# A change to a kernel

A Trainium2 kernel in raw Bass. Each change is traced through the code before it is run; then its result is given, and at the end why.

## The inputs

From the reference program:

~~~python
kernel_name = 'mk_gnn_preln_d2_gnn_r64_6399ad'
_drawn_inputs = setup_inputs
def setup_inputs(seed: int=0):
    np.random.seed(seed)
    _w = jnp.asarray
    def _rec_inputs():
        import jax
        import jax.numpy as jnp
        _gk = jax.random.key(seed)
        x = -0.0008691 + 1 * jax.random.normal(jax.random.fold_in(_gk, 1), (100000, 128), jnp.float32)
        _s = jax.random.randint(jax.random.fold_in(_gk, 2), (12500,), 0, 100000, jnp.int32)
        _d = jax.random.randint(jax.random.fold_in(_gk, 3), (12500,), 0, 100000, jnp.int32)
        _loop = jnp.arange(100000, dtype=jnp.int32)
        src = jnp.concatenate([_s, _d, _loop])
        dst = jnp.concatenate([_d, _s, _loop])
        _o = jnp.argsort(dst, stable=True)
        src = src[_o]
        dst = dst[_o]
        return (x, src, dst)
    x, src, dst = _rec_inputs()
    def _L0_gnn_setup():
        import jax, jax.numpy as jnp
        import numpy as np
        N = 10000
        E = 10000
        D_IN = 128
        D_OUT = 128
        key = jax.random.key(seed)
        k1, k2, k3, k4, k5, k6 = jax.random.split(key, 6)
        x = jax.random.normal(k1, (N, D_IN), dtype=jnp.float32)
        edge_index = jax.random.randint(k2, (2, E), 0, N, dtype=jnp.int64)
        s = 1.0 / np.sqrt(D_IN)
        W_self = jax.random.uniform(k3, (D_OUT, D_IN), jnp.float32, -s, s)
        b_self = jax.random.uniform(k4, (D_OUT,), jnp.float32, -s, s)
        W_neigh = jax.random.uniform(k5, (D_OUT, D_IN), jnp.float32, -s, s)
        b_neigh = jax.random.uniform(k6, (D_OUT,), jnp.float32, -s, s)
        return {'x': x, 'edge_index': edge_index, 'W_self': W_self, 'b_self': b_self, 'W_neigh': W_neigh, 'b_neigh': b_neigh}
    _L0_gnn_all = _L0_gnn_setup()
    _L0_gnn_in = {k: v for k, v in _L0_gnn_all.items() if k in ('W_self', 'b_self', 'W_neigh', 'b_neigh')}
    del _L0_gnn_all
    def _L1_gnn_setup():
        import jax, jax.numpy as jnp
        import numpy as np
        N_NODES = 100000
        N_EDGES = 9375
        D_FEAT = 128
        key = jax.random.key(seed)
        k1, k2 = jax.random.split(key)
        x = jax.random.normal(k1, (N_NODES, D_FEAT), dtype=jnp.float32)
        edge_index = jax.random.randint(k2, (2, N_EDGES), 0, N_NODES, dtype=jnp.int64)
        return {'x': x, 'edge_index': edge_index}
    _L1_gnn_all = _L1_gnn_setup()
    _L1_gnn_in = {k: v for k, v in _L1_gnn_all.items() if k in ()}
    del _L1_gnn_all
    return {'x': x, 'src': src, 'dst': dst, 'L0_gnn_W_self': _L0_gnn_in['W_self'], 'L0_gnn_b_self': _L0_gnn_in['b_self'], 'L0_gnn_W_neigh': _L0_gnn_in['W_neigh'], 'L0_gnn_b_neigh': _L0_gnn_in['b_neigh']}
def setup_inputs(seed=0):
    import zlib
    import numpy as np
    out = dict(_drawn_inputs(seed))
    spreads = {}
    factors = {}
    for name, (base, spread) in spreads.items():
        noise = np.random.default_rng([zlib.crc32(name.encode()), seed]).standard_normal(out[name].shape)
        drawn = base * np.exp(spread * noise) if base else spread * noise
        out[name] = jnp.asarray(drawn.astype(out[name].dtype))
    for name, factor in factors.items():
        out[name] = (out[name] * factor).astype(out[name].dtype)
    return out
~~~

## The kernel

This version passes the check below. Parts that the changes do not touch are left out, as marked.

~~~python
from contextlib import ExitStack
import concourse.bass as bass
from concourse import mybir
f32 = mybir.dt.float32
bf16 = mybir.dt.bfloat16
i32 = mybir.dt.int32
ALU = mybir.AluOpType
ACT = mybir.ActivationFunctionType
AX = mybir.AxisListType
P = 128
D = 128
BT = 8
GT = 4
PAIRS = BT // 2
ROWS = BT + PAIRS
DRAWS = 3
ROWS1 = BT + DRAWS
HALF = 32
XW = 132
SLOTS = 64
RING = (10, 8)
EARLY = 6
HR = (2, 4)
HT = 5
BANKS = 5
LOT = (5, 4)
LAG = (3, 2)
# ... lines 28 to 33 stand in the diff
SHIFT_AHEAD = 2
START_AHEAD = (1, 1, 1, 1, 2, 2, 2, 3, 3, 3)
EPS = 1e-5
SHIFT = 17
SAMPLE = 8
WIN = 208
LOOKED = 200
def padded_sizes(n, e):
    nodes = -(-n // (BT * P)) * (BT * P)
    edges = -(-e // P) * P
    assert edges - e <= nodes - n
    return nodes, edges, edges - e
def window_sizes(edges):
    per = -(-edges // (SAMPLE * P))
    return per, -(-(SAMPLE * P * per + WIN) // WIN) * WIN
def gnn(nc, x, src, dst, w_self, b_self, w_neigh, b_neigh, samples, pairs, out, loops):
    N, E = x.shape[0], src.shape[0]
    assert N < 1 << SHIFT and N % (BT * P) == 0 and dst.shape[0] == E + 1
    NB = N // (BT * P)
    NT = NB * BT
    ITERS = [(NB - GATHER_AHEAD - 1) // r for r in RING]
    ER = P
    EC = E // ER
    assert ER * EC == E
    TP = 112
    TB = NT // TP
    assert TP * TB == NT
    PER, REACH = window_sizes(E)
    LAST_SAMPLE = float(P * PER - 1)
    GROUP_BLOCKS = TP // BT
    COLS = GROUP_BLOCKS * PAIRS
    CHECKS = 8
    CUTS = (0, 6, 12)
    PRODUCTS = ((0, 1), (1, 2), (0, 2), (1, 0), (2, 1), (2, 0))
    LOOKUPS = (range(0, 2), range(2, TB))
    BEGIN = {2: 3, 3: 17, 4: 31, 5: 45, 6: 59}
    assert all(BEGIN[g] + 13 <= (GROUP_BLOCKS * g // LOT[0] - 1) * LOT[0] + LOT[0] - 1 - GATHER_AHEAD for g in BEGIN)
    RUNS_AT = 74
    MASK_AT, MOVE_AT, JOIN_AT = 73, 76, 84
    COUNT_AT, SUM_AT = 87, 90
    NO_LINK = float(1 << 26)
    TOP = float(P << SHIFT)
    NG = N // P
    def first(i, n):
        return isinstance(i, int) and i < n
    def place(l, turn, off):
        return turn * RING[l] + off, off % RING[l], turn + off // RING[l] + 1
    def landed(l, s, turn, off):
        before = 16 * PAIRS * len(range(s, NB, RING[0])) if l else 0
        return before + 16 * (PAIRS, DRAWS)[l] * place(l, turn, off)[2]
    def there(l, turn, off):
        return not isinstance(turn, int) or 0 <= turn * RING[l] + off < NB
    def due(k, ahead):
        return [i for i in range(NB) if i - min(ahead, (START_AHEAD + (ahead,) * NB)[i]) == k]
    def together(turn, off):
        if not there(1, turn, off):
            return 0
# ... lines 91 to 98 stand in the diff
        if l == 0:
            for off in range(-GATHER_AHEAD, NB + LAG[0]):
                step(0, off)
            return
        for off in range(-GATHER_AHEAD, RING[l]):
            step(0, off)
        with eng.Fori(1, ITERS[l]) as turn:
            for off in range(RING[l]):
                step(turn, off)
        for off in range(ITERS[l] * RING[l], NB + LAG[0]):
            step(0, off)
    def stores_before(l, turn, off):
        return turn * (RING[l] // HR[l]) + off // HR[l]
    def group_of(i):
        return min(i, NB - 1) // GROUP_BLOCKS
    def joins_at(k):
        return 1 if k == 2 else next((g for g in BEGIN if BEGIN[g] + 11 == k), None)
    def table_parts(table, banks):
        for k, (n0, n1) in enumerate(((0, 4 * GROUP_BLOCKS), (4 * GROUP_BLOCKS, NB))):
            for a in range(2):
                q = slice(SLOTS * a, SLOTS * a + SLOTS)
                yield (table[q, :, n0:n1].rearrange("p j n -> p n j"),
                       banks[k][q, 0:BT * (n1 - n0)].rearrange("p (n a j) -> p n a j", a=2, j=PAIRS)[:, :, a, :])
    def either(eng, fast, general):
        eng.wait_ge(s_flag, 1)
        with eng.If(eng.value_load(flag[0:1, 0:1], min_val=0, max_val=1)):
            fast()
        with eng.Else():
            general()
    x1_table = nc.dram_tensor("x1_table", (N, XW), f32, kind="Internal").ap()
    sum_out = nc.dram_tensor("sum_out", (N, XW), f32, kind="Internal").ap()
    sum_in = nc.dram_tensor("sum_in", (N, XW), f32, kind="Internal").ap()
    ctx = ExitStack()
    with ctx:
        def sb(name, shape, dt=f32):
            return ctx.enter_context(nc.sbuf_tensor(name, shape, dt))
        def ps(name, shape):
            return ctx.enter_context(nc.psum_tensor(name, shape, f32))
        def sem(name):
            return ctx.enter_context(nc.semaphore(name))
        ident = sb("ident", [P, P])
        ones = sb("ones", [P, P])
        halves = sb("halves", [P, 2], bf16)
        iota_n = sb("iota_n", [P, P])
        eps = sb("eps", [P, 1])
        wraw = sb("wraw", [P, 2, D])
        wsT = sb("wsT", [P, D])
        wnT = sb("wnT", [P, D])
        brow = sb("brow", [1, 2, D])
        bsum = sb("bsum", [1, 2, D])
        bpart = sb("bpart", [1, 3, GT, D], bf16)
        bias3 = sb("bias3", [P, GT * D], bf16)
        ones3 = sb("ones3", [P, P], bf16)
        parts1 = sb("parts1", [P, BT], bf16)
        es = sb("es", [ER, EC], i32)
        ed = sb("ed", [ER, EC], i32)
        S8 = sb("S8", [P, PER + 1], i32)
        S8f = sb("S8f", [P, PER + 1])
        next8 = sb("next8", [P, 1])
        start = sb("start", [TP, TB])
        end = sb("end", [TP, TB])
        cnt_in = sb("cnt_in", [TP, TB])
        seen = sb("seen", [TP, PER])
        ptr_f = sb("ptr_f", [TP, TB])
        ptr_i = sb("ptr_i", [TP, TB], i32)
        win = sb("win", [TP, TB, 2 * WIN], i32)
        mark = sb("mark", [TP, 3, LOOKED])
        wd = sb("wd", [TP, LOOKED])
        codes = sb("codes", [TP, TB, SLOTS])
        codes2 = sb("codes2", [TP, 2, SLOTS])
        codeT = sb("codeT", [P, PAIRS, GROUP_BLOCKS], i32)
        decoded = sb("decoded", [P, 4, PAIRS, GROUP_BLOCKS], i32)
        picked = sb("picked", [P, 3, PAIRS, GROUP_BLOCKS])
        fillrow = sb("fillrow", [P, PAIRS, NB])
        iota_2 = sb("iota_2", [P, PAIRS, P])
        dli = sb("dli", [TP, TB, SLOTS], i32)
        upto = sb("upto", [TP, TB, SLOTS])
# ... lines 176 to 180 left out
        SRC = sb("SRC", [P, PAIRS, NB + max(LOT)], i32)
        DL = sb("DL", [P, PAIRS, NB])
        DISL = sb("DISL", [P, PAIRS, NB])
        held = sb("held", [P, 3, PAIRS, NB])
        moved = sb("moved", [P, 3, PAIRS, NB])
        joint = sb("joint", [P, 2, NB])
        DL1 = sb("DL1", [P, PAIRS, NB])
        SRC1 = sb("SRC1", [P, DRAWS, NB + max(LOT)], i32)
        SLOT = ROWS * XW
        X = sb("X", [P, max(RING), SLOT])
        late = X[:, EARLY:max(RING), :].rearrange("p s c -> p (s c)")
        assert 3 * EC + 3 * NT <= (max(RING) - EARLY) * SLOT
# ... lines 193 to 195 left out
        IDX = sb("IDX", [P, max(RING), PAIRS], i32)
        ST = sb("ST", [P, max(RING), ROWS, 3])
        sd = sb("sd", [P, max(RING), ROWS])
        rstd = sb("rstd", [P, max(RING), ROWS])
        scale = sb("scale", [P, max(RING), ROWS])
        factor = sb("factor", [P, max(RING), ROWS])
        shift = sb("shift", [P, max(RING), ROWS])
        KEPT = (ROWS, DRAWS)
# ... lines 204 to 230 left out
        def got(s):
            return X[:, s, BT * XW:ROWS * XW].rearrange("p (k d) -> p k d", k=PAIRS)
# ... lines 233 to 273 left out
        s_part = sem("digit_cut")
# ... lines 275 to 278 left out
        s_found = sem("sample_rows_found")
# ... lines 280 to 283 left out
        s_facts = sem("edge_facts_ready")
        s_digits = sem("digits_ready")
# ... lines 286 to 303 left out
        x_loaded = [sem(f"x_loaded{s}") for s in range(max(RING))]
        gathered = [sem(f"gathered{s}") for s in range(max(RING))]
        stored = [[sem(f"stored{l}_{s}") for s in range(HR[l])] for l in range(2)]
        idx_staged = [sem(f"idx_staged{l}") for l in range(2)]
        idx_seen = [sem(f"idx_seen{l}") for l in range(2)]
# ... lines 309 to 314 left out
        row_scaled = sem("last_row_scaled")
        row_ready = sem("last_row_ready")
# ... lines 317 to 344 left out
        def _(sp):
# ... lines 346 to 364 left out
            def step(l, turn, off):
                old = off - LAG[l]
                if not there(l, turn, old):
# ... lines 368 to 373 left out
                if there(l, turn, old + RING[l]):
                    load(l, turn, old + RING[l])
                store(l, turn, old)
            for s in range(EARLY):
# ... lines 378 to 383 left out
            sp.wait_ge(s_found, 2)
            sp.wait_ge(s_facts, 2)
            sp.wait_ge(s_digits, 2 * len(CUTS))
            for s in range(EARLY, RING[0]):
# ... lines 388 to 399 left out
            for s in range(HR[0]):
                sp.wait_ge(stored[0][s], 16 * len(range(s, NB, HR[0])))
            def fast():
                for s in range(RING[1]):
                    load(1, 0, s)
                schedule(1, sp, lambda turn, off: step(1, turn, off))
                for s in range(HR[1]):
                    sp.wait_ge(stored[1][s], 16 * len(range(s, NB, HR[1])))
            def general():
                sp.wait_ge(g_clean, 1)
                for k, table in enumerate((sum_out, sum_in)):
                    with sp.Fori(0, NB) as i:
                        sp.dma_start(table[bass.ds(i * (BT * P), BT * P), :].rearrange("(p j) d -> p (j d)", p=P),
                                     g_zero).then_inc(g_zeroed, 16)
                    sp.wait_ge(g_zeroed, 16 * NB * (k + 1))
                for r, source, sums, target, w in ((2, x, sum_out, x1_table, XW), (4, x1_table, sum_in, out, D)):
                    sp.wait_ge(gs["put"][r - 1], 16 * EC)
                    def tile(n, r0):
                        v = D if r == 2 else XW
                        if not first(n, 1):
                            sp.wait_ge(gs["put"][r], 16 * n)
                        sp.dma_start(g_rows[:, 0:v], source[bass.ds(r0, P), 0:v]).then_inc(gs["got"][r], 16)
                        sp.dma_start(g_own, sums[bass.ds(r0, P), :]).then_inc(gs["got"][r], 16)
                        sp.dma_start(g_in, sum_in[bass.ds(r0, P), :]).then_inc(gs["got"][r], 16)
                        sp.wait_ge(gs["new"][r], n + 1)
                        sp.dma_start(target[bass.ds(r0, P), :], g_y[:, 0:w]).then_inc(gs["put"][r], 16)
                    tile(0, 0)
                    with sp.Fori(1, NG) as n:
                        tile(n, n * P)
                    sp.wait_ge(gs["put"][r], 16 * NG)
            either(sp, fast, general)
        @block.gpsimd
        def _(pool):
            nc.gpsimd.iota(starts, pattern=[[P, NT]], base=0, channel_multiplier=0,
                           allow_small_or_imprecise_dtypes=True).then_inc(s_const, 1)
            nc.gpsimd.iota(start[:, :], pattern=[[P * TP, TB]], base=0, channel_multiplier=P,
                           allow_small_or_imprecise_dtypes=True).then_inc(s_const, 1)
            nc.gpsimd.iota(S8f[:, PER:PER + 1], pattern=[[0, 1]], base=0, channel_multiplier=PER,
                           allow_small_or_imprecise_dtypes=True).then_inc(s_const, 1)
            nc.gpsimd.memset(ident[:, :], 0.0).then_inc(s_const, 1)
            pool.wait_ge(s_const, 4)
            nc.gpsimd.affine_select(out=ident[:, :], in_=ident[:, :], compare_op=ALU.not_equal, fill=1.0,
                                    base=0, pattern=[[-1, P]], channel_multiplier=1).then_inc(s_const, 1)
            nc.gpsimd.iota(iota_n[:, :], pattern=[[1, P]], base=0, channel_multiplier=0,
                           allow_small_or_imprecise_dtypes=True).then_inc(s_const, 1)
            nc.gpsimd.iota(fillrow[:, :, :], pattern=[[2, PAIRS], [BT * P, NB]], base=0, channel_multiplier=BT,
                           allow_small_or_imprecise_dtypes=True).then_inc(s_const, 1)
            def window(b):
                nc.gpsimd.indirect_dma_start(
                    win[:, b, :], None, pairs.rearrange("(r c) -> r c", c=2 * WIN),
                    bass.IndirectOffsetOnAxis(ap=ptr_i[:, b:b + 1], axis=1)).then_inc(s_win[b], 16)
            pool.wait_ge(s_ptr, 1)
            for b in LOOKUPS[0]:
                window(b)
            pool.wait_ge(s_ptr, len(LOOKUPS))
            for b in range(len(LOOKUPS[0]), TB):
                window(b)
            nc.gpsimd.iota(iota_2[:, 0:DRAWS, :], pattern=[[0, DRAWS], [1, P]], base=0, channel_multiplier=0,
                           allow_small_or_imprecise_dtypes=True).then_inc(s_const, 1)
            nc.gpsimd.iota(iota_2[:, DRAWS:PAIRS, :], pattern=[[0, 1], [1, P]], base=P, channel_multiplier=0,
                           allow_small_or_imprecise_dtypes=True).then_inc(s_const, 1)
            pool.wait_ge(s_pad, 1)
            def stage(l, turn, off):
                i, s, _ = place(l, turn, off)
                n = min(LOT[l], NB - i) if isinstance(i, int) else LOT[l]
                if not first(i, RING[l]):
                    pool.wait_ge(st_ready[l], i - RING[l] + LOT[l])
                    pool.sem_inc(idx_seen[l], 1)
                if l == 0:
                    pool.wait_ge(s_tab, group_of(i + n - 1) + 1)
                    pool.sem_inc(idx_seen[l], 1)
                nc.gpsimd.tensor_copy(IDX[:, s:s + n, 0:(PAIRS, DRAWS)[l]],
                                      (SRC, SRC1)[l][:, :, bass.ds(i, n)].rearrange("p k b -> p b k")
                                      ).then_inc(idx_staged[l], 1)
            def may_gather(l, turn, off):
                i, s, _ = place(l, turn, off)
                if not first(i, RING[l]):
                    pool.wait_ge(h_ready[l], 2 * (i - RING[l]) + 2)
                    pool.sem_inc(idx_seen[l], 1)
# ... lines 479 to 486 stand in the diff
            def last_row1(turn, off):
                i, s, _ = place(1, turn, off)
                r = ROWS1 - 1
                pool.wait_ge(norm_ready[1], lots(turn, off))
                pool.sem_inc(idx_seen[1], 1)
                if not first(i, HR[1]):
                    pool.wait_ge(agg_ready, i - HR[1] + 1)
                    pool.sem_inc(idx_seen[1], 1)
                h = H[1][:, off % HR[1], DRAWS - 1, :]
                nc.gpsimd.tensor_scalar(h, row(1, s, r), scale[:, s, r:r + 1], shift[:, s, r:r + 1],
                                        ALU.mult, ALU.add).then_inc(row_scaled, 1)
                pool.wait_ge(row_scaled, pool_rows(turn, off))
                pool.sem_inc(idx_seen[1], 1)
                nc.gpsimd.tensor_scalar(h, h, 0.0, None, ALU.max).then_inc(row_ready, 1)
            def last_row(turn, off):
                i, s, _ = place(0, turn, off)
                r = ROWS - 1
                pool.wait_ge(norm_ready[0], i + 1)
                pool.sem_inc(idx_seen[0], 1)
                if not first(i, HR[0]):
                    pool.wait_ge(aT_ps, i - HR[0] + 1)
                    pool.sem_inc(idx_seen[0], 1)
# ... lines 509 to 515 stand in the diff
                i, s, _ = place(1, turn, off)
                for k in range(n):
                    _, q, uses = place(1, turn, off + k)
                    pool.wait_ge(x_loaded[q], (uses + len(range(q, NB, RING[0]))) * 16)
                    pool.sem_inc(idx_seen[1], 1)
                    pool.wait_ge(gathered[q], landed(1, q, turn, off + k))
                    pool.sem_inc(idx_seen[1], 1)
                if not first(i, RING[1]):
                    pool.wait_ge(scale_made, lots(turn, off) - RING[1] // 2)
                    pool.sem_inc(idx_seen[1], 1)
                of_own = X[:, s:s + n, 0:BT * XW].rearrange("p n (j d) -> p n j d", j=BT)[:, :, :, D]
                of_got = X[:, s:s + n, BT * XW:ROWS * XW].rearrange("p n (k d) -> p n k d", k=PAIRS)[:, :, 0:DRAWS, D]
                nc.gpsimd.tensor_tensor(factor[:, s:s + n, 0:BT], of_own, of_own, ALU.mult)
                nc.gpsimd.tensor_tensor(factor[:, s:s + n, BT:ROWS1], of_got,
# ... lines 530 to 536 stand in the diff
                        pool.wait_ge(s_tab1, 2)
                        pool.sem_inc(idx_seen[1], 1)
                    factors(turn, off + 2, together(turn, off + 2))
                if l == 1 and there(l, turn, off + 1) and by_pool(off + 1):
                    last_row1(turn, off + 1)
                gathers(l, turn, off + GATHER_AHEAD)
            def gathers(l, turn, off):
                i, s, _ = place(l, turn, off)
                if there(l, turn, off + 1) and (off + 1) % LOT[l] == 0 and not (first(turn, 1) and off < 0):
                    stage(l, turn, off + 1)
                if not there(l, turn, off):
                    return
                may_gather(l, turn, off)
                table, w = ((x, D), (x1_table, XW))[l]
                for k in range((PAIRS, DRAWS)[l]):
                    nc.gpsimd.indirect_dma_start(
                        got(s)[:, k, 0:w], None, table,
                        bass.IndirectOffsetOnAxis(ap=IDX[:, s, k:k + 1], axis=0)).then_inc(gathered[s], 16)
            stage(0, 0, 0)
            schedule(0, pool, lambda turn, off: step(0, turn, off))
            def fast():
                for s in range(HR[0]):
                    pool.wait_ge(stored[0][s], 16 * len(range(s, NB, HR[0])))
                pool.wait_ge(s_tab1, 1)
                stage(1, 0, 0)
                schedule(1, pool, lambda turn, off: step(1, turn, off))
            def general():
                pool.wait_ge(g_zeroed, 16 * 2 * NB)
                for r, table, sums in ((0, x, sum_out), (1, None, sum_in), (3, x1_table, sum_in)):
                    if r == 3:
                        pool.wait_ge(gs["put"][2], 16 * NG)
                    def lot(c):
                        pool.wait_ge(gs["idx"][r], c + 1)
                        pool.sem_inc(idx_seen[0], 1)
                        if table is not None:
                            w = D if r == 0 else XW
                            nc.gpsimd.indirect_dma_start(
                                g_rows[0:ER, 0:w], None, table,
                                bass.IndirectOffsetOnAxis(ap=g_idx[0:ER, 1:2], axis=0)).then_inc(gs["got"][r], 16)
                        if not first(c, 1):
                            pool.wait_ge(gs["put"][r], 16 * c)
                            pool.sem_inc(idx_seen[0], 1)
                        nc.gpsimd.indirect_dma_start(
                            g_acc[0:ER, :], None, sums,
                            bass.IndirectOffsetOnAxis(ap=g_idx[0:ER, 0:1], axis=0)).then_inc(gs["old"][r], 16)
                        pool.wait_ge(gs["new"][r], c + 1)
                        pool.sem_inc(idx_seen[0], 1)
                        nc.gpsimd.indirect_dma_start(
                            sums, bass.IndirectOffsetOnAxis(ap=g_idx[0:ER, 0:1], axis=0),
                            g_new[0:ER, :], None).then_inc(gs["put"][r], 16)
                    lot(0)
                    with pool.Fori(1, EC) as c:
                        lot(c)
                    pool.wait_ge(gs["put"][r], 16 * EC)
            either(pool, fast, general)
        @block.scalar
        def _(act):
            def digit(n):
                act.wait_ge(s_part, n + 1)
                nc.scalar.activation(digits[:, n // 3, n % 3, 0:EC], part[:, n % 2, :], ACT.Copy, bias=1.0
                                     ).then_inc(s_digits, 1)
            def take_codes(g):
                act.wait_ge(s_codeT, g + 1)
                if g > 0:
                    act.wait_ge(s_tab, g)
                for a in range(2):
                    q = slice(SLOTS * a, SLOTS * a + SLOTS)
                    last = nc.scalar.activation(codeT[q, :, :].rearrange("p j n -> p n j"),
                                                turned(g)[q, :].rearrange("p (n a j) -> p n a j", a=2, j=PAIRS)[:, :, a, :],
                                                ACT.Copy, bias=TOP, scale=-1.0)
                last.then_inc(s_coded, 1)
            act.wait_ge(s_wT, 2)
            nc.scalar.copy(wsT[:, :], p_O[2][:, 0:D])
            nc.scalar.copy(wnT[:, :], p_O[2][:, D:2 * D]).then_inc(s_wcopied, 1)
            digit(0)
            digit(1)
            take_codes(0)
            for n in range(2, 2 * len(CUTS)):
                digit(n)
            def root0(turn, off):
                i, s, _ = place(0, turn, off)
                act.wait_ge(st_ready[0], i + 1)
                nc.scalar.activation(sd[:, s, :], ST[:, s, :, 2], ACT.Sqrt, bias=eps[:, 0:1], scale=1.0 / D
                                     ).then_inc(sd_ready[0], 1)
            def roots1(turn, off, n):
                i, s, _ = place(1, turn, off)
                act.wait_ge(st_ready[1], i + n)
                nc.scalar.activation(sd[:, s:s + n, 0:ROWS1], ST[:, s:s + n, 0:ROWS1, 2], ACT.Sqrt, bias=eps[:, 0:1],
                                     scale=1.0 / D).then_inc(sd_ready[1], 1)
            def normalise(l, turn, off, rows):
                i, s, _ = place(l, turn, off)
                y = off % HR[l]
                if rows[0] == 0:
                    act.wait_ge(norm_ready[l], lots(turn, off) if l else i + 1)
                    if not first(i, HR[l]):
                        act.wait_ge((aT_ps, agg_ready)[l], i - HR[l] + 1)
                        if l == 1:
                            act.wait_ge(y_ready, i - HR[1] + 1)
                if l == 1 and first(i, HR[1]) and i == HR[1] - 1:
                    act.wait_ge(s_disT, 2)
                for r in rows:
                    if l == 0:
                        o = H[0][:, y, r, :]
                    elif r >= BT:
                        o = H[1][:, y, r - BT, :]
                    else:
                        o = outs1[y][r % 2][:, P * (r // 2):P * (r // 2) + P]
                    last = nc.scalar.activation(o, row(l, s, r), ACT.Relu,
                                                bias=shift[:, s, r:r + 1], scale=scale[:, s, r:r + 1])
                    if r == BT - 1 or r == rows[-1] and r > BT:
                        last.then_inc(h_ready[l], 1)
            def spill_h(turn, off, g):
                i, _, _ = place(0, turn, off)
                act.wait_ge(hT_ps, 2 * i + g + 1)
                if not first(i, HT):
                    act.wait_ge(prod_ready[g], i - HT + 1)
                nc.scalar.copy(hT[:, off % HT, g, :], p_T[g][:, :]).then_inc(hT_sb, 1)
            def spill_a(turn, off, g):
                i, _, _ = place(0, turn, off)
                act.wait_ge(aT_ps, i + 1)
                nc.scalar.copy(aT[:, off % 2, g, :], p_T[g][:, :]).then_inc(aT_sb, 1)
            def dis(turn, off):
                i, _, _ = place(0, turn, off)
                act.wait_ge(counts_read, i + 1)
                if not first(i, HR[0]):
                    act.wait_ge(stored[0][off % HR[0]], stores_before(0, turn, off) * 16)
                nc.scalar.activation(made(0, off % HR[0])[:, :, D].rearrange("p (g j) -> p g j", g=2),
                                     rc[:, off % HT, :].rearrange("p (j g) -> p g j", g=2), ACT.Sqrt
                                     ).then_inc(dis_ready, 1)
            def step0(turn, off):
                starting = off < len(START_AHEAD)
                if not starting:
                    for i in due(off, ROOT_AHEAD):
                        root0(turn, i)
                if there(0, turn, off):
                    spill_h(turn, off, 0)
                    spill_h(turn, off, 1)
                if there(0, turn, off - 3):
                    dis(turn, off - 3)
                if starting:
                    for i in due(off, ROOT_AHEAD):
                        root0(turn, i)
                if there(0, turn, off + 1):
                    normalise(0, turn, off + 1, range(0, MID if joins_at(off) is None else CODES_AFTER))
                if joins_at(off) is not None:
                    take_codes(joins_at(off))
                    normalise(0, turn, off + 1, range(CODES_AFTER, MID))
                if off == RUNS_AT + 4:
                    act.wait_ge(s_runs, 1)
                    nc.scalar.activation(roots[:, :, :], upto[:, :, :], ACT.Sqrt, bias=ones[0:TP, 0:1]).then_inc(s_roots, 1)
                if there(0, turn, off):
# ... lines 688 to 694 stand in the diff
                if together(turn, off + 2):
                    roots1(turn, off + 2, together(turn, off + 2))
                if there(1, turn, off + 1):
                    normalise(1, turn, off + 1, range(MID1, ROWS1 - by_pool(off + 1)))
            schedule(0, act, step0)
            act.wait_ge(s_disT, 1)
            for o, i in table_parts(DISL, banks_dis):
                last = nc.scalar.copy(o, i)
            last.then_inc(s_disl, 1)
            def fast():
                act.wait_ge(s_disl, 1)
                for to, of, j in moves():
                    act.dma_start(moved[to, 2, slot_of(of), :], DISL[of, j, :]).then_inc(s_moved, 16)
                schedule(1, act, step1)
            def general():
                for r, n in ((0, EC), (2, NG), (3, EC)):
                    def root_of(c):
                        act.wait_ge(gs["var"][r], c + 1)
                        nc.scalar.activation(g_sd, g_mv[:, 1:2], ACT.Sqrt, bias=eps[:, 0:1]).then_inc(gs["sd"][r], 1)
                        if r == 2:
                            act.wait_ge(gs["diag"][r], c + 1)
                            nc.scalar.activation(g_c[:, 2:3], g_c[:, 1:2], ACT.Sqrt).then_inc(gs["keys"][r], 1)
                    root_of(0)
                    with act.Fori(1, n) as c:
                        root_of(c)
            either(act, fast, general)
        @block.tensor
        def _(pe):
            def turn_codes(g):
                pe.wait_ge(s_codes, g + 1)
                if g > 0:
                    pe.wait_ge(s_coded, g)
                nc.tensor.transpose(turned(g), codes2[:, :, :].rearrange("p a b -> p (a b)"), ident[0:TP, 0:TP]
                                    ).then_inc(s_codeT, 1)
            pe.wait_ge(s_const, 5)
            pe.wait_ge(s_w, 64)
            nc.tensor.transpose(p_O[2][:, 0:D], wraw[:, 0, :], ident[:, :]).then_inc(s_wT, 1)
            nc.tensor.transpose(p_O[2][:, D:2 * D], wraw[:, 1, :], ident[:, :]).then_inc(s_wT, 1)
            pe.wait_ge(s_hot, 1)
            for b in range(TB):
                last = nc.tensor.matmul(found(b), hot[:, TP * b:TP * b + TP], S8f[:, :], start=True, stop=True)
                if b in (LOOKUPS[0][-1], TB - 1):
                    last.then_inc(s_found, 1)
            turn_codes(0)
            pe.wait_ge(s_facts, 2)
            pe.wait_ge(s_digits, 2 * len(CUTS))
            pairs_of = [(facts[:, 0, :], None), (facts[:, 1, :], facts[:, 2, :])]
            pairs_of += [(digits[:, 0, f, :], digits[:, 1, g, :]) for f, g in PRODUCTS]
            for m, (left, right) in enumerate(pairs_of):
                for c in range(0, PADDED, P):
                    other = ones3[:, :] if right is None else right[:, c:c + P]
                    last = nc.tensor.matmul(product(m), left[:, c:c + P], other, start=(c == 0), stop=(c == PADDED - P))
            last.then_inc(s_prod, 1)
            pe.wait_ge(s_wcopied, 1)
            pe.wait_ge(s_bias, 48)
            def transpose_h(turn, off, g):
                i, _, _ = place(0, turn, off)
                if not first(i, 1):
                    pe.wait_ge(aT_sb, 2 * i + g - 1)
                for j in range(GT):
                    last = nc.tensor.matmul(p_T[g][:, P * j:P * j + P], H[0][:, off % HR[0], GT * g + j, :], ident[:, :],
                                            start=(j == 0), stop=False, is_transpose=True, skip_group_check=True)
                last.then_inc(hT_ps, 1)
            def aggregate(turn, off):
# ... lines 759 to 765 stand in the diff
                if not first(i, 1):
                    pe.wait_ge(counts_read, i)
                if joins is not None:
                    turn_codes(joins)
                if off == SUM_AT:
                    pe.wait_ge(s_sums, 1)
                    nc.tensor.matmul(p_c[0:1, TP:TP + 2 * CHECKS], ones[:, 0:1], checks[:, :, :].rearrange("p a b -> p (a b)"),
                                     start=True, stop=True).then_inc(s_total, 1)
                for j in range(GT):
                    for g in range(2):
                        q = slice(SLOTS * g, SLOTS * g + SLOTS)
                        nc.tensor.matmul(p_T[g][:, P * j:P * j + P], H[0][q, p, BT + j, :], SEL[0][q, p, j, :],
                                         start=False, stop=(j == GT - 1), skip_group_check=True)
                if joins is not None:
                    pe.wait_ge(s_coded, joins + 1)
                if off == SUM_AT:
                    pe.wait_ge(s_total_read, 1)
                for j in range(PAIRS):
                    c = 2 * j
                    nc.tensor.matmul(p_c[:, c:c + 2], SEL_high[:, p, j, :, 1], halves[:, :], start=(j == 0), stop=False,
                                     skip_group_check=True)
                last = nc.tensor.matmul(p_c[:, 0:BT], ones3[:, :], parts1[:, :], start=False, stop=True,
                                        skip_group_check=True)
                last.then_inc(aT_ps, 1)
            def neighbours(turn, off, g):
                i, _, _ = place(0, turn, off)
                back, used = divmod(g + 1, 2)
                if not first(i, 3 - back):
                    pe.wait_ge(prod_used[used], i - 2 + back)
                if off == 1 and g == 1:
                    pe.wait_ge(s_prod_read, 1)
                pe.wait_ge(aT_sb, 2 * i + g + 1)
                for j in range(GT):
                    c = slice(P * j, P * j + P)
                    last = nc.tensor.matmul(out0(off, g)[:, c], aT[:, off % 2, g, c], wnT[:, :],
                                            start=(j == 0), stop=False, skip_group_check=True)
                last.then_inc(n_ready[g], 1)
            def selves(turn, off, g):
                i, _, _ = place(0, turn, off)
                pe.wait_ge(n_scaled[g], i + 1)
                nc.tensor.matmul(out0(off, g)[:, :], ones3[:, :], bias3[:, :], start=False, stop=False,
                                 skip_group_check=True)
                for j in range(GT):
                    c = slice(P * j, P * j + P)
                    last = nc.tensor.matmul(out0(off, g)[:, c], hT[:, off % HT, g, c], wsT[:, :],
                                            start=False, stop=(j == GT - 1), skip_group_check=True)
                last.then_inc(prod_ready[g], 1)
            def step0(turn, off):
                this, last, before = (there(0, turn, off - k) for k in range(3))
                if this:
                    pe.wait_ge(h_ready[0], 2 * place(0, turn, off)[0] + 1)
                    transpose_h(turn, off, 0)
                    transpose_h(turn, off, 1)
                if last:
                    neighbours(turn, off - 1, 0)
                if before:
                    selves(turn, off - 2, 0)
                if this:
                    aggregate(turn, off)
                if last:
                    neighbours(turn, off - 1, 1)
                if off == NB:
                    pe.wait_ge(s_dis2, 1)
                    pe.wait_ge(prod_used[1], NB - 2)
                    pe.wait_ge(counts_read, NB)
                    for b in range(TB):
                        c = TP * (b % 4)
                        turned_dis = nc.tensor.transpose(banks_dis[b // 4][:, c:c + TP],
                                                         dis2[:, b, :, :].rearrange("p a b -> p (a b)"), ident[0:TP, 0:TP])
                    turned_dis.then_inc(s_disT, 1)
                if before:
                    selves(turn, off - 2, 1)
            def step1(turn, off):
                i, _, _ = place(1, turn, off)
                this, last = there(1, turn, off), there(1, turn, off - 1)
                if this:
                    if by_pool(off):
                        pe.wait_ge(row_ready, pool_rows(turn, off))
# ... lines 844 to 869 left out
            def general():
                for g in range(2):
                    pe.wait_ge(prod_used[g], NB)
# ... lines 873 to 904 left out
        def _(dve):
# ... lines 906 to 917 left out
            V.memset(of_edges[:, :, EC:PADDED], 0.0).then_inc(s_facts, 1)
# ... lines 919 to 927 left out
            def point(n):
                c = slice(LOOKUPS[n][0], LOOKUPS[n][-1] + 1)
                dve.wait_ge(s_found, n + 1)
# ... lines 931 to 942 left out
            def cut_digit(n):
                e, k = divmod(n, len(CUTS))
                if n >= 2:
                    dve.wait_ge(s_digits, n - 1)
                V.tensor_scalar(part[:, n % 2, :], (es, ed)[e][:, :], CUTS[k], 63, ALU.arith_shift_right,
                                ALU.bitwise_and).then_inc(s_part, 1)
            def compare_edges():
                V.tensor_tensor(facts[:, 0, 0:EC], ed[:, :], en[:, :], ALU.is_gt)
                V.tensor_tensor(facts[:, 1, 0:EC], ed[:, :], en[:, :], ALU.not_equal)
                V.tensor_tensor(facts[:, 2, 0:EC], ed[:, :], es[:, :], ALU.is_equal).then_inc(s_facts, 1)
# ... lines 953 to 993 left out
            def hold_links():
# ... lines 995 to 997 left out
                V.tensor_tensor(held[:, 1, :, :], SRC[:, :, 0:NB], held[:, 2, :, :], ALU.mult).then_inc(s_held, 1)
            def join_links(part_of):
# ... lines 1000 to 1007 left out
                if part_of == 1:
# ... lines 1009 to 1012 left out
                    V.tensor_tensor(SRC1[:, :, 0:NB], moved[:, 1, 0:DRAWS, :], held[:, 2, 0:DRAWS, :], ALU.add
# ... lines 1014 to 1144 left out
            V.memset(SRC1[:, :, NB:], 0)
            V.memset(SRC[:, :, NB:], 0).then_inc(s_pad, 1)
            for n in range(3, 2 * len(CUTS)):
# ... lines 1148 to 1160 left out
            def stats(l, turn, off):
                i, s, uses = place(l, turn, off)
                if l == 1:
                    uses = uses + len(range(s, NB, RING[0]))
                dve.wait_ge(x_loaded[s], uses * 16)
                for r in range(0, ROWS, 2):
# ... lines 1167 to 1228 left out
            def finish1(turn, off, g):
                i, s, _ = place(1, turn, off)
                y = off % HR[1]
                if g == 0:
                    if first(i, HR[1]):
                        for k in range(HR[0]):
                            dve.wait_ge(stored[0][k], 16 * len(range(k, NB, HR[0])))
# ... lines 1236 to 1242 left out
            def step0(turn, off):
                this, last, before = (there(0, turn, off - k) for k in range(1, 4))
# ... lines 1245 to 1264 left out
                if there(0, turn, off + 1):
# ... lines 1266 to 1271 left out
            def step1(turn, off):
                if there(1, turn, off + 3):
                    stats(1, turn, off + 3)
                n = together(turn, off + 2)
                if there(1, turn, off - 2):
# ... lines 1277 to 1279 left out
                if there(1, turn, off + 1):
# ... lines 1281 to 1284 left out
                if there(1, turn, off - 2):
# ... lines 1286 to 1291 left out
            def general():
# ... lines 1293 to 1310 left out
                def norm(r, c, rows, by):
                    V_ = slice(0, rows)
                    then(V.bn_stats(g_st[V_, :], g_rows[V_, 0:D]))
                    dve.sem_inc(g_clean, 1)
# ... lines 1315 to 1340 left out
                def tile(r, n):
# ... lines 1342 to 1350 left out
                    dve.sem_inc(gs["msg"][r], 1)
# ... lines 1352 to 1410 left out
~~~

## The check

Each version is built for the chip and then run in the instruction-level simulator with its race detector on. The run must end, and the outputs must be finite and agree with the reference within bounds. A version can fail by a data race, a semaphore race, a deadlock, NaN or inf, wrong values, a read of memory that it has not written, or a refusal by the build. The simulator fills memory that was never written with NaN and refuses most reads of bytes that still belong to an earlier tile.

## Change 1, to the kernel above

~~~diff
--- before.py
+++ after.py
@@ -28,6 +28,7 @@
 MID = 8
 MID1 = 6
 CODES_AFTER = 3
+FIRST_ROWS = 6
 GATHER_AHEAD = 6
 STATS_AHEAD = 4
 ROOT_AHEAD = 3
@@ -91,8 +92,10 @@
         return 1 if first(place(1, turn, off)[0], 2) else 2 * (off % 2 == 0)
     def by_pool(off):
         return off % 2 == 1
+    def own_rows(i):
+        return len(range(FIRST_ROWS, i + 1))
     def pool_rows(turn, off):
-        return NB + turn * (RING[1] // 2) + (off + 1) // 2
+        return own_rows(NB - 1) + turn * (RING[1] // 2) + (off + 1) // 2
     def lots(turn, off):
         return 1 if first(place(1, turn, off)[0], 1) else turn * (RING[1] // 2) + off // 2 + 2
     def schedule(l, eng, step):
@@ -479,8 +482,12 @@
                     if l == 1 and by_pool(off):
                         pool.wait_ge(row_ready, pool_rows(turn, off) - RING[1] // 2)
                         pool.sem_inc(idx_seen[1], 1)
-                    if l == 0:
-                        pool.wait_ge(row_ready, i - RING[0] + 1)
+                    if l == 0 and own_rows(i - RING[0]):
+                        pool.wait_ge(row_ready, own_rows(i - RING[0]))
+                        pool.sem_inc(idx_seen[0], 1)
+                if l == 0 and i == EARLY:
+                    for done, times in ((s_found, 2), (s_facts, 2), (s_digits, 2 * len(CUTS))):
+                        pool.wait_ge(done, times)
                         pool.sem_inc(idx_seen[0], 1)
                 pool.wait_ge(idx_staged[l], turn * (RING[l] // LOT[l]) + off // LOT[l] + 1)
                 pool.sem_inc(idx_seen[l], 1)
@@ -509,7 +516,7 @@
                 h = H[0][:, off % HR[0], r, :]
                 nc.gpsimd.tensor_scalar(h, row(0, s, r), scale[:, s, r:r + 1], shift[:, s, r:r + 1],
                                         ALU.mult, ALU.add).then_inc(row_scaled, 1)
-                pool.wait_ge(row_scaled, i + 1)
+                pool.wait_ge(row_scaled, own_rows(i))
                 pool.sem_inc(idx_seen[0], 1)
                 nc.gpsimd.tensor_scalar(h, h, 0.0, None, ALU.max).then_inc(row_ready, 1)
             def factors(turn, off, n):
@@ -530,7 +537,7 @@
                                         moved[:, 2, 0:DRAWS, bass.ds(i, n)].rearrange("p k b -> p b k"), ALU.mult
                                         ).then_inc(factored, 1)
             def step(l, turn, off):
-                if l == 0 and there(l, turn, off + 1):
+                if l == 0 and there(l, turn, off + 1) and own_rows(off + 1):
                     last_row(turn, off + 1)
                 if l == 1 and together(turn, off + 2):
                     if first(place(1, turn, off + 2)[0], 1):
@@ -688,7 +695,7 @@
                     spill_a(turn, off, 0)
                     spill_a(turn, off, 1)
                 if there(0, turn, off + 1):
-                    normalise(0, turn, off + 1, range(MID, ROWS - 1))
+                    normalise(0, turn, off + 1, range(MID, ROWS if not own_rows(off + 1) else ROWS - 1))
             def step1(turn, off):
                 if there(1, turn, off + 1):
                     normalise(1, turn, off + 1, range(0, MID1))
@@ -759,7 +766,8 @@
                 i, _, _ = place(0, turn, off)
                 p = off % HR[0]
                 pe.wait_ge(h_ready[0], 2 * i + 2)
-                pe.wait_ge(row_ready, i + 1)
+                if own_rows(i):
+                    pe.wait_ge(row_ready, own_rows(i))
                 pe.wait_ge(sel_ready[0], i + 1)
                 pe.wait_ge(hT_sb, 2 * i + 2)
                 joins = joins_at(off)
~~~

### Trace

1. The diff, hunk by hunk.
 - Constant `FIRST_ROWS = 6`.
 - New `own_rows(i)`; `pool_rows` starts from `own_rows(NB - 1)` instead of `NB`. Touches the targets of `row_scaled` and `row_ready`.
 - `may_gather`: the `row_ready` target for layer 0 changes; at `i == EARLY` three waits (`s_found`, `s_facts`, `s_digits`) are added before gathers into X.
 - `last_row`: the `row_scaled` target becomes `own_rows(i)`.
 - Pool `step`: `last_row` runs only where `own_rows(off + 1)` is nonzero.
 - ACT `step0`: the second `normalise` covers `range(MID, ROWS)` for early blocks, so row 11 of H[0].
 - PE `aggregate`: `row_ready` wait becomes conditional, target `own_rows(i)`.

2. Constants. 100000 nodes pad to a multiple of 1024, so NB = 98, and NT = 784. `own_rows(i)` is the length of `range(6, i + 1)`: 0 for i = 0..5, 1 at i = 6, 11 at i = 16, 92 at i = 97. For layer 0, `schedule` passes turn 0 and Python integers from -6 to 100, so every argument of `own_rows` is an integer, and the range never meets a register. `i == EARLY` is behind `l == 0`.

3. Do the Pool counts agree? `last_row` runs for blocks 6..97, 92 times, each with one `row_scaled` and one `row_ready`. Block 6 waits `row_scaled` for 1, block 97 for 92. In layer 1 the Pool takes odd offsets: off 1 gives `pool_rows` = 92 + 0 + 1 = 93, off 3 gives 94, off 7 gives 96, turn 1 off 1 gives 92 + 4 + 1 = 97. `last_row1` waits that value on `row_scaled`, and PE `step1` waits it on `row_ready`. The base of 92 matches what layer 0 leaves. The reuse wait `pool_rows(turn, off) - RING[1] // 2` at turn 1 off 1 gives 93, the row of layer 1 block 1, eight blocks earlier. Counts agree.

4. PE side. Block 0: `own_rows` 0, no `row_ready` wait; what orders row 11 of H[0] before `H[0][q, p, BT + j, :]` with j = 3? PE waits `h_ready[0]` at 2*i + 2 = 2. In `normalise`, the increments sit at `r == BT - 1`, row 7, and at `r == rows[-1] and r > BT`. With rows 8..11 the latter is at r = 11 once; row 8 is not above BT. So the second increment is on the instruction that writes row 11. The Trainium skill's page on PSUM says engine-attached updates fire on completion and the ScalarE queue is strict FIFO, so rows 8..10 are earlier. Block 6: rows 8..10, increment at 10, and PE also waits `row_ready` for 1. Block 97: `row_ready` for 92. All covered.

5. The split at joins: with `joins_at(2) = 1`, off = 2 prepares block 3 in `range(0, 3)`, then `range(3, 8)`, then the last call of `range(8, 12)`. Increments: none at row 2 (not above BT), one at row 7, one at row 11. Two per block still.

6. Is H[0]'s two-slot reuse safe when the writer changes? Block 2's row 11 on ACT overwrites block 0's: the call with `rows[0] == 0` has already waited `aT_ps` for 2 - 2 + 1 = 1 on the same queue. At the handover, block 6 (slot 0) is written by Pool after block 4 by ACT. Pool waits `aT_ps` for 6 - 2 + 1 = 5, which says the aggregate of block 4 completed, and that aggregate waited `h_ready` 10, ACT's row 11 of block 4. Block 7 against block 5: `aT_ps` 6. Write after write and write after read are both ordered.

7. Inputs of ACT's row 11: `row(0, s, 11)`, `scale[:, s, 11:12]`, `shift[:, s, 11:12]`. ACT waited `norm_ready[0]` for i + 1 in the first call, the same level that `last_row` used. A Relu activation with per-partition pointer scale and bias is the form already used for rows 8..10, and SBUF operands are legal on ScalarE. Numerically it is max(scale*x + shift, 0), the same as the two Pool instructions.

8. Gather slot reuse. Block 10 into slot 0 must follow every read of block 0's row 11. `h_ready[0]` target is 2*(10 - 10) + 2 = 2, which now includes row 11. Block 15 over block 5: 12, likewise. Block 16 over block 6: `own_rows(6)` = 1, so `row_ready` ≥ 1. Block 97 over block 87: 82, the 82nd `last_row`. DVE statistics of the old block are ordered before `norm_ready`, hence before those ACT rows.

9. The removed early `last_row` calls also held Pool at `norm_ready` 1..6. What did that protect? Slots 6..9 of X are `late`, shared by setup arrays. Pool's gather of block 6 happens in step off = 0, and previously followed the wait for `norm_ready` 2. Now it could run ahead while the setup still reads. The new waits at i = 6 are `s_found` 2, `s_facts` 2, `s_digits` 6, exactly the ones SP makes before loading `range(EARLY, RING[0])`. SP writes up to BT*XW = 1056 columns of each 1584-column slot, the gathers the other 528. The layout lines are left out, but the assert sizes them as 3*EC + 3*NT: if each piece is EC = 977 or NT = 784 columns, none fits wholly in a 528-column gap, so the SP waits must already protect each array. PE's `hot` ends at `s_found`, the comparison at `s_facts`, ACT's `part` at `s_digits`. Blocks 7..9 follow in Pool's issue order after the waits, and block 16 onwards is far later.

10. Can those waits hang? Pool reaches i = 6 after `s_ptr`, the window gathers, `s_pad`, the staging behind `s_tab` 1, and gathers 0..5. `s_digits` 6 needs ACT's `take_codes(0)` and DVE's `cut_digit` 3..5, printed immediately after `s_pad`. `take_codes(0)` needs `turn_codes(0)` on PE, which needs `s_codes` 1, from DVE work ahead of `s_tab`. No link needs gather 6 or later. `s_facts` reaches 2 through the memset and `compare_edges`. No cycle in the printed lines.

11. Does a missing early wait expose IDX or `scale`? `stage` for block 10 writes slots 0..4 after `st_ready[0]` ≥ 5; for block 5 it fills unused slots 5..9. `scale` of slot 6 for block 16 is rewritten only after that block's gathered data, which waited `row_ready` 1. Layer 1 starts after `stored[0]`, past all `row_ready` counts. The new increments go only to `idx_seen[0]`, for which no printed wait exists.

12. Weighing: no fault found. The riskiest new access is Pool's gather of block 6 into memory that setup arrays share; the triple wait at `i == EARLY` closes it. The handover at block 6 in H[0] is closed by `aT_ps` 5. Remaining doubt lies in left-out lines that may wait on `row_ready` with old counts. The forecast is a pass.

Verdict before the run: it passes the check (chance of passing: 88 in 100).

### Result

The version passed the check. It also gave the right result on a Trainium2 chip.

## Why change 1 passed

A near version failed with a data race:

~~~text
RaceCondition: Single-core race (core 0)
WRITE(X) without proper synchronization with prior op READ(X) which is Activation instruction #9, but this WRITE is only synchronized with Activation instructions through #6. The current op is SDMA packets on SWDGE queue 0 (qPoolDynamic) engines 0,1,2,3,4,5,6,7,8,9,10,11,12,13,14,15 (#31 on engine 0).
Prior Instruction I-4309 : ACT Activation wait:S[digit_cut]>=5 out=[dt.bfloat16@area_set+4096:[[18560, 128], [1, 977]]] in=[dt.int32@X_set+10481:[[15840, 128], [1, 977]], 1, 1, 0] func=ActivationFunctionType.Copy  update:S[digits_ready]++1
[cut]
~~~

From that version to this one:

~~~diff
--- before.py
+++ after.py
@@ -485,4 +485,8 @@
                     if l == 0 and own_rows(i - RING[0]):
                         pool.wait_ge(row_ready, own_rows(i - RING[0]))
+                        pool.sem_inc(idx_seen[0], 1)
+                if l == 0 and i == EARLY:
+                    for done, times in ((s_found, 2), (s_facts, 2), (s_digits, 2 * len(CUTS))):
+                        pool.wait_ge(done, times)
                         pool.sem_inc(idx_seen[0], 1)
                 pool.wait_ge(idx_staged[l], turn * (RING[l] // LOT[l]) + off // LOT[l] + 1)
~~~

The weak place is Pool's gather of block 6. It writes X slot 6, and slots 6 to 9 also hold the setup arrays in `late`. Before the change, Pool's step at off 0 ran `last_row` for block 1, with `pool.wait_ge(norm_ready[0], i + 1)` at 2, ahead of that gather. The DVE lines that raise that count are left out; it should depend on ACT's `root0`, which stands in ACT's FIFO behind every `digit` call. Dropping `last_row` for blocks 0 to 5 removed that protection.

The new `if l == 0 and i == EARLY` waits restore it through `s_digits` at 6.

The near version lacks exactly those waits. Its message names ACT's read at `X_set+10481`, 977 columns, under `digit_cut` at least 5: that is `digit(4)`, reading half 0 of `part`. The read covers 10481 to 11457; the four gathers into slot 6 write 128 columns each between 10560 and 11083, and no other slot's gathers reach the read, so the write is a Pool gather into slot 6, of which block 6's come first. Counting ACT's printed instructions from 1, number 6 ends `take_codes(0)`, likely reached through `s_tab`, and number 9 is `digit(4)`.

The deciding rule comes from the code and the message: a write into shared X must wait for the last setup read of those bytes.

The trace in hindsight. The forecast was right. Step 9 decided it: it asked what the removed `norm_ready` waits had protected and closed the gather with the three waits at `i == EARLY`, which is the access the near version's message reports. The counts recompute: 92 layer 0 rows, `pool_rows` 93 to 97, `h_ready` 2 and 12, `row_ready` 82 for block 97. Step 9 inferred the layout of `late` from the assert; the message confirms one array, at column 977 past slot 6's start. Step 10 rested on left-out DVE lines for the order of `s_codes` and the `cut_digit` loop's body. The pass settles the no-hang claim and step 12's doubt about old `row_ready` counts in left-out lines, for this run.

To carry over. When a change moves work off a queue, list what the removed waits ordered besides that work: here a Pool wait on `norm_ready` also kept gathers out of a buffer shared with setup arrays. Check that a new wait reaches the last setup read before the first write there.
